# Transformer layer: query-axis softmax attention, SwiGLU feed-forward, four layer norms

A Trainium2 kernel in raw Bass for eight cores, and a series of changes to it. Each change is traced through the code, then its result is given.

Each core takes two batch rows; `build` appends instructions to five per-engine lists, a model clock (`P.tick`, `P.later`) decides where delayed steps enter them, and `flush` emits each list with explicit semaphore waits. In the ramp, `x` tiles go through `xl` and `xn` into the transposed `xnT`, by TensorE through `tp` for five blocks and by transposing DMA for three, and the projections are stored in `qk_d` and `v_d`. Attention scores, exponentials and products with the scaled values form the `side` list, which `run_side` interleaves with the last four projection blocks and with the feed-forward blocks. The feed-forward streams `wgu` tiles, forms SiLU from tanh, keeps `hT` and `wd` resident, and adds the normalised result into `x1` before the store. `wgu`, `th`, `hT`, `wd` and `y4` reuse the bytes of the closed ramp buffers, and the tokens in `xl_idle`, `th_idle`, `hT_idle` and `ramp_idle` together with the ordinary data waits order that reuse.

## The reference

~~~python
import numpy as np
import jax
import jax.numpy as jnp
def _softmax(x, axis=-1):
    return jax.nn.softmax(x, axis=axis)
def _gelu(x):
    return jax.nn.gelu(x, approximate=True)
def _silu(x):
    return jax.nn.silu(x)
def _sigmoid(x):
    return jax.nn.sigmoid(x)
def _layernorm(x, axis=-1, eps=1e-5):
    m = jnp.mean(x, axis=axis, keepdims=True)
    v = jnp.var(x, axis=axis, keepdims=True)
    return (x - m) / jnp.sqrt(v + eps)
def _scatter_add(tgt, idx, src, axis=0):
    return tgt.at[idx].add(src)
def _segment_sum(src, seg, n):
    return jax.ops.segment_sum(src, seg, n)
kernel_name = 'mk_sandwich_d1_jaxref_1024_491c61'
def setup_inputs(seed: int = 0):
    np.random.seed(seed)
    _w = jnp.asarray
    def _L0_attn_setup():
        import jax, jax.numpy as jnp
        import numpy as np
        HEADS = 8
        K_SIZE = 64
        key = jax.random.key(seed)
        k1, k2, k3, k4 = jax.random.split(key, 4)
        B, C, D = (4, 2048, 1024)
        return {'x': jax.random.normal(k1, (B, C, D), dtype=jnp.float32), 'Mq': jax.random.normal(k2, (D, HEADS * K_SIZE), dtype=jnp.float32) * 0.02, 'Mk': jax.random.normal(k3, (D, HEADS * K_SIZE), dtype=jnp.float32) * 0.02, 'Mv': jax.random.normal(k4, (D, 1024), dtype=jnp.float32) * 0.02}
    _L0_attn_in = _L0_attn_setup()
    def _L0_ffn_setup():
        import jax, jax.numpy as jnp
        import numpy as np
        DIM = 1024
        HIDDEN = 3072
        SCALE = 1.0 / 127.0
        def _dequant(w_int, dtype):
            return w_int.astype(dtype) * jnp.asarray(SCALE, dtype)
        key = jax.random.key(seed)
        k_x, k_g, k_u, k_d = jax.random.split(key, 4)
        x = jax.random.normal(k_x, (4, 2048, DIM), dtype=jnp.float32)
        w_gate = jax.random.randint(k_g, (HIDDEN, DIM), -127, 128, dtype=jnp.int32)
        w_up = jax.random.randint(k_u, (HIDDEN, DIM), -127, 128, dtype=jnp.int32)
        w_down = jax.random.randint(k_d, (DIM, HIDDEN), -127, 128, dtype=jnp.int32)
        return {'x': x, 'w_gate': w_gate, 'w_up': w_up, 'w_down': w_down}
    _L0_ffn_in = _L0_ffn_setup()
    _d = {
        "L0_attn_x": _L0_attn_in["x"],
        "L0_attn_Mq": _L0_attn_in["Mq"],
        "L0_attn_Mk": _L0_attn_in["Mk"],
        "L0_attn_Mv": _L0_attn_in["Mv"],
        "L0_ffn_w_gate": _L0_ffn_in["w_gate"],
        "L0_ffn_w_up": _L0_ffn_in["w_up"],
        "L0_ffn_w_down": _L0_ffn_in["w_down"],
    }
    _x0 = _d["L0_attn_x"]
    _d["L0_attn_x"] = jax.random.normal(jax.random.fold_in(jax.random.key(seed), 1), (16, 2048, 1024), dtype=_x0.dtype)
    del _x0
    return _d
def reference(L0_attn_x, L0_attn_Mq, L0_attn_Mk, L0_attn_Mv, L0_ffn_w_gate, L0_ffn_w_up, L0_ffn_w_down):
    def _L0_attn_ref(x, Mq, Mk, Mv):
        import jax, jax.numpy as jnp
        import numpy as np
        HEADS = 8
        K_SIZE = 64
        B, C, _ = x.shape
        H, K = (HEADS, K_SIZE)
        V = Mv.shape[1] // H
        q = (x @ Mq).reshape(B, H, C, K)
        k = (x @ Mk).reshape(B, H, C, K)
        v = (x @ Mv).reshape(B, H, C, V)
        scores = jnp.einsum('bhqk,bhck->bhqc', q, k).reshape(B * H, C, C)
        att = jax.nn.softmax(scores / jnp.sqrt(jnp.float32(K)), axis=1)
        att4 = att.reshape(B, C, H, C)
        out = jnp.einsum('bqhc,bhcd->bqhd', att4, v)
        return out.reshape(B, C, H * V)
    def _L0_ffn_ref(x, w_gate, w_up, w_down):
        import jax, jax.numpy as jnp
        import numpy as np
        DIM = 1024
        HIDDEN = 3072
        SCALE = 1.0 / 127.0
        def _dequant(w_int, dtype):
            return w_int.astype(dtype) * jnp.asarray(SCALE, dtype)
        wg = _dequant(w_gate, x.dtype)
        wu = _dequant(w_up, x.dtype)
        wd = _dequant(w_down, x.dtype)
        gate = jnp.einsum('bsd,hd->bsh', x, wg)
        up = jnp.einsum('bsd,hd->bsh', x, wu)
        h = jax.nn.silu(gate) * up
        return jnp.einsum('bsh,dh->bsd', h, wd)
    x = L0_attn_x
    x = x + _layernorm(_L0_attn_ref(_layernorm(x, axis=-1), L0_attn_Mq, L0_attn_Mk, L0_attn_Mv), axis=-1)
    x = x + _layernorm(_L0_ffn_ref(_layernorm(x, axis=-1), L0_ffn_w_gate, L0_ffn_w_up, L0_ffn_w_down), axis=-1)
    return x
~~~

## The kernel

This version passes the check below.

~~~python
import numpy as np
from contextlib import ExitStack
import concourse.bass as bass
import concourse.mybir as mybir
from concourse.bass_utils import run_bass_kernel_spmd
from concourse.alu_op_type import AluOpType
F32 = mybir.dt.float32
BF16 = mybir.dt.bfloat16
I32 = mybir.dt.int32
AF = mybir.ActivationFunctionType
AL = AluOpType
NB = 2
D = 1024
HID = 3072
NHT = 24
EPS = 1e-5
EPS4 = 1e-5 * (254.0 * 127.0 * 127.0) ** 2
NBLK = 8
NKT = 256
LAG = 2
LEAD = 6.0
QUIET = 5
MM = 0.216
SPACE = 1.6
class Program:
    ENGINES = ("tensor", "scalar", "vector", "gpsimd", "sync")
    def __init__(self, nc, es):
        self.nc, self.es = nc, es
        self.h, self.count = {}, {}
        self.ops = {e: [] for e in self.ENGINES}
        self.now, self.pending, self.order = 0.0, [], 0
        self.beside = lambda share: None
        for e in ("tensor", "scalar", "vector", "gpsimd"):
            self.sem("c_" + e)
    def sem(self, name):
        self.h[name] = self.es.enter_context(self.nc.semaphore(name))
        self.count[name] = 0
        return name
    def put(self, eng, fn, waits, inc=None, amt=1):
        self.ops[eng].append(([w for w in waits if w is not None], fn, inc, amt))
        if inc is None:
            return None
        self.count[inc] += amt
        return (inc, self.count[inc])
    def act(self, fn, *waits):
        return self.put("scalar", fn, waits, "c_scalar")
    def dve(self, fn, *waits):
        return self.put("vector", fn, waits, "c_vector")
    def pool(self, fn, *waits):
        return self.put("gpsimd", fn, waits, "c_gpsimd")
    def mm(self, out, lhsT, rhs, start, stop, waits=(), done=False):
        return self.put(
            "tensor", lambda t: t.matmul(out, lhsT, rhs, start=start, stop=stop),
            waits, "c_tensor" if done else None)
    def dma(self, eng, dst, src, sem, *waits):
        return self.put(eng, lambda e: e.dma_start(dst, src), waits, sem, 16)
    def flip(self, dst, src, sem, *waits):
        return self.put("sync", lambda e: e.dma_start_transpose(dst, src), waits, sem, 16)
    def later(self, delay, fn):
        self.order += 1
        self.pending.append((self.now + delay, self.order, fn))
    def tick(self, cost):
        self.now += cost
        while True:
            due = sorted(p for p in self.pending if p[0] <= self.now)
            if not due:
                return
            self.pending.remove(due[0])
            due[0][2]()
    def spent(self, cost, share):
        self.tick(cost)
        self.beside(share)
    def drain(self):
        while self.pending:
            self.tick(1.0)
    def flush(self):
        with self.nc.Block("main") as block:
            for name in self.ENGINES:
                def body(eng, ops=self.ops[name]):
                    seen = {}
                    for waits, fn, inc, amt in ops:
                        for s, v in waits:
                            if seen.get(s, 0) < v:
                                seen[s] = v
                                eng.wait_ge(self.h[s], v)
                        if fn is None:
                            continue
                        made = fn(eng)
                        if inc is not None:
                            made.then_inc(self.h[inc], amt)
                getattr(block, name)(body)
def build():
    nc = bass.Bass("TRN2", target_bir_lowering=False, dynamic_dma_scratch_size=16384)
    x_hbm = nc.dram_tensor("x", [NB, 2048, D], F32, kind="ExternalInput").ap()
    mq_hbm = nc.dram_tensor("mq", [D, 512], F32, kind="ExternalInput").ap()
    mk_hbm = nc.dram_tensor("mk", [D, 512], F32, kind="ExternalInput").ap()
    mv_hbm = nc.dram_tensor("mv", [D, D], F32, kind="ExternalInput").ap()
    gu_hbm = nc.dram_tensor("gu", [NHT, 128, 2048], I32, kind="ExternalInput").ap()
    wd_hbm = nc.dram_tensor("wd", [NHT, 128, 1024], I32, kind="ExternalInput").ap()
    out_hbm = nc.dram_tensor("out", [NB, 2048, D], F32, kind="ExternalOutput").ap()
    gu_bf = nc.dram_tensor("gu_bf", [NHT, 128, 2048], BF16, kind="Internal").ap()
    qk_d = nc.dram_tensor("qk_d", [16, 128, 3072], BF16, kind="Internal").ap()
    v_d = nc.dram_tensor("v_d", [NB * 16, 128, 1024], BF16, kind="Internal").ap()
    es = ExitStack()
    P = Program(nc, es)
    def sb(name, shape, dt, scope=es):
        return scope.enter_context(nc.sbuf_tensor(name, shape, dt))
    def pt(name, shape, dt):
        return es.enter_context(nc.psum_tensor(name, shape, dt))
    q_xl = [P.sem(f"q_xl{i}") for i in range(4)]
    q_xnT = [P.sem(f"q_xnT{i}") for i in range(8)]
    q_w = [P.sem(f"q_w{i}") for i in range(3)]
    q_qks = [P.sem(f"q_qks{i}") for i in range(NBLK)]
    q_vs = [P.sem(f"q_vs{i}") for i in range(4)]
    q_qk = [P.sem(f"q_qk{i}") for i in range(2)]
    q_v = [P.sem(f"q_v{i}") for i in range(6)]
    q_x1 = [P.sem(f"q_x1{i}") for i in range(8)]
    q_x2T = [P.sem(f"q_x2T{i}") for i in range(8)]
    q_conv = [P.sem(f"q_conv{i}") for i in range(12)]
    q_wgu = [P.sem(f"q_wgu{i}") for i in range(4)]
    q_wd = P.sem("q_wd")
    q_out = [P.sem(f"q_out{i}") for i in range(8)]
    mhalf = sb("mhalf", [128, 2], F32)
    ident = sb("ident", [128, 128], BF16)
    io_p = sb("io_p", [128, 128], F32)
    io_c = sb("io_c", [128, 128], F32)
    bnA = sb("bnA", [128, 48], F32)
    mvA = sb("mvA", [128, 8], F32)
    vfA = sb("vfA", [128, 4], F32)
    rsA = sb("rsA", [128, 4], F32)
    nbA = sb("nbA", [128, 4], F32)
    bnB = sb("bnB", [128, 96], F32)
    mvB = sb("mvB", [128, 16], F32)
    vfB = sb("vfB", [128, 8], F32)
    rsB = sb("rsB", [128, 8], F32)
    nbB = sb("nbB", [128, 8], F32)
    bnC = sb("bnC", [128, 24], F32)
    mvC = sb("mvC", [128, 4], F32)
    vfC = sb("vfC", [128, 2], F32)
    rsC = sb("rsC", [128, 2], F32)
    nbC = sb("nbC", [128, 2], F32)
    accx = sb("accx", [128, 16], F32)
    ssum = sb("ssum", [128, 8], F32)
    rsx = sb("rsx", [128, 8], F32)
    E = [sb(f"E{i}", [128, 2048], BF16) for i in range(4)]
    vt = [sb(f"vt{i}", [128, 1024], BF16) for i in range(6)]
    qk = [sb(f"qk{i}", [128, 3072], BF16) for i in range(2)]
    x1 = [sb(f"x1_{i}", [128, 1024], F32) for i in range(8)]
    y2 = [sb(f"y2_{i}", [128, 1024], F32) for i in range(2)]
    x2 = [sb(f"x2_{i}", [128, 1024], BF16) for i in range(2)]
    x2T = [sb(f"x2T{i}", [128, 8 * 512], BF16) for i in range(2)]
    ramp = ExitStack()
    xl = [sb(f"xl{i}", [128, 1024], F32, ramp) for i in range(4)]
    xn = [sb(f"xn{i}", [128, 1024], BF16, ramp) for i in range(4)]
    wq = sb("wq", [128, 8 * 512], BF16, ramp)
    wk = sb("wk", [128, 8 * 512], BF16, ramp)
    wv = sb("wv", [128, 8 * 1024], BF16, ramp)
    xnT = [sb(f"xnT{i}", [128, 8 * 512], BF16, ramp) for i in range(2)]
    vst = [sb(f"vst{i}", [128, 2048], BF16, ramp) for i in range(4)]
    qst = [sb(f"qst{i}", [128, 2048], BF16, ramp) for i in range(2)]
    kst = [sb(f"kst{i}", [128, 2048], BF16, ramp) for i in range(2)]
    ramp.close()
    wgu = [sb(f"wgu{i}", [128, 2048], BF16) for i in range(4)]
    th = [sb(f"th{i}", [128, 512], F32) for i in range(2)]
    hT = sb("hT", [128, NHT * 512], BF16)
    wd = sb("wd_sb", [128, NHT * 1024], BF16)
    y4 = [sb(f"y4_{i}", [128, 1024], F32) for i in range(2)]
    Op = [pt(f"Op{i}", [128, 1024], F32) for i in range(2)]
    early = ExitStack()
    tp = [early.enter_context(nc.psum_tensor(f"tp{i}", [128, 1024], BF16)) for i in range(2)]
    early.close()
    Sp = pt("Sp", [128, 1024], F32)
    F = [pt(f"F{i}", [128, 512], F32) for i in range(2)]
    const_done = P.dve(lambda v: v.memset(mhalf[:, :], -0.5))
    P.pool(lambda g: g.iota(io_p[:, :], pattern=[[0, 128]], base=0, channel_multiplier=1,
                            allow_small_or_imprecise_dtypes=True))
    io_done = P.pool(lambda g: g.iota(io_c[:, :], pattern=[[1, 128]], base=0, channel_multiplier=0,
                                      allow_small_or_imprecise_dtypes=True))
    ident_done = P.dve(lambda v: v.tensor_tensor(ident[:, :], io_p[:, :], io_c[:, :], AL.is_equal), io_done)
    def ln_stats(src, bn, mv, vf, rs, s, eps, *waits):
        P.dve(lambda v: v.bn_stats(bn[:, 12 * s:12 * s + 6], src[:, 0:512]), *waits)
        t = P.dve(lambda v: v.bn_stats(bn[:, 12 * s + 6:12 * s + 12], src[:, 512:1024]))
        t = P.dve(lambda v: v.bn_aggr(mv[:, 2 * s:2 * s + 2], bn[:, 12 * s:12 * s + 12]), t)
        t = P.dve(lambda v: v.tensor_scalar(
            vf[:, s:s + 1], mv[:, 2 * s + 1:2 * s + 2], eps, None, AL.add), t)
        return P.pool(lambda g: g.tensor_tensor(
            rs[:, s:s + 1], vf[:, s:s + 1], mhalf[:, 0:1], AL.pow), t, const_done)
    def ln_apply(dst, src, mv, rs, s, *waits):
        return P.dve(lambda v: v.tensor_scalar(
            dst[:, :], src[:, :], mv[:, 2 * s:2 * s + 1], rs[:, s:s + 1],
            AL.subtract, AL.mult), *waits)
    def ln_shift(mv, rs, nb, s, ready):
        return P.pool(lambda g: g.tensor_scalar(
            nb[:, s:s + 1], mv[:, 2 * s:2 * s + 1], rs[:, s:s + 1], -1.0, AL.mult, AL.mult), ready)
    def ln_scale(dst, y, rs, nb, s, *waits):
        return P.act(lambda a: a.activation(dst[:, :], y[:, :], AF.Identity, bias=nb[:, s:s + 1],
                                            scale=rs[:, s:s + 1]), *waits)
    def add_tile(xt, y, *waits):
        return P.dve(lambda v: v.tensor_tensor(xt[:, :], xt[:, :], y[:, :], AL.add), *waits)
    xl_tok, xl_free, xn_read, xnT_tok, tp_free, proj_done = {}, {}, {}, {}, {}, {}
    def load_x(T, *waits):
        xl_tok[T] = P.dma("sync", xl[T % 4][:, :],
                          x_hbm[T // 16, 128 * (T % 16):128 * (T % 16 + 1), :],
                          q_xl[T % 4], *waits)
    def ln1(T):
        s, blk, j = T % 4, T // 4, T % 4
        ready = ln_stats(xl[s], bnA, mvA, vfA, rsA, s, EPS, xl_tok[T])
        dst = bass.AP(xnT[blk % 2], 128 * j, [[4096, 128], [512, 8], [1, 128]])
        over = proj_done[blk - 2] if blk >= 2 else None
        if blk < 5:
            ready = ln_shift(mvA, rsA, nbA, s, ready)
        def finish():
            if blk < 5:
                t = ln_scale(xn[T % 4], xl[s], rsA, nbA, s, ready, xn_read[T - 4] if T >= 4 else None)
                P.later(1.2, lambda: turn(t))
            else:
                t = ln_apply(xn[T % 4], xl[s], mvA, rsA, s, ready, xn_read[T - 4])
                xn_read[T] = xnT_tok[T] = P.flip(dst, xn[T % 4][:, :], q_xnT[4 * (blk % 2) + j], t, over)
            xl_free[T] = t
            if T + 4 < 32:
                load_x(T + 4, t, w_tok[0])
        def turn(t):
            bank = tp[T % 2]
            for dt in range(8):
                first = [t, tp_free.get(T - 2), ident_done] if dt == 0 else ()
                done = P.put("tensor", lambda e, dt=dt: e.transpose(
                    bank[:, 128 * dt:128 * (dt + 1)], xn[T % 4][:, 128 * dt:128 * (dt + 1)],
                    ident[:, :]), first, "c_tensor" if dt == 7 else None)
            xn_read[T] = done
            xnT_tok[T] = tp_free[T] = P.act(lambda a: a.copy(dst, bank[:, :]), done, over)
        P.later(2.2, finish)
    evac_n = [0]
    def evac(dst, bank, done, *waits):
        evac_n[0] += 1
        if evac_n[0] % 2:
            return P.dve(lambda v: v.tensor_copy(dst, bank), done, *waits)
        return P.act(lambda a: a.copy(dst, bank), done, *waits)
    bank_free = {}
    qk_stored, v_stored = {}, {}
    def proj_units(blk, banks):
        par = blk % 2
        xT = xnT[par]
        qk_ev, v_ev = {}, {}
        turn = [0]
        def bank():
            turn[0] += 1
            return banks[turn[0] % len(banks)]
        def group(lhs, rhs, ready):
            name, ap = bank()
            done = None
            for dt in range(8):
                first = [bank_free.get(name), *ready] if dt == 0 else ()
                done = P.mm(ap, lhs(dt), rhs(dt), dt == 0, dt == 7, first, done=dt == 7)
                if dt == 3:
                    P.spent(4 * MM, 0.5)
            return name, ap, done
        def qk_unit(which, i):
            w, st = (wq, qst[par]) if which == 0 else (wk, kst[par])
            ready = [w_tok[which], *(xnT_tok[4 * blk + j] for j in range(4))]
            name, ap, done = group(lambda dt: w[:, 512 * dt + 128 * i:512 * dt + 128 * (i + 1)],
                                   lambda dt: xT[:, 512 * dt:512 * (dt + 1)], ready)
            dst = bass.AP(st, 256 * i, [[2048, 128], [1024, 2], [1, 256]])
            prev = [qk_stored[blk - 2]] if blk >= 2 else []
            qk_ev[i] = bank_free[name] = evac(dst, ap, done, *prev)
            if i == 3:
                ev = [qk_ev[n] for n in range(4)]
                row = 2 * blk * 128 * 3072
                if which == 0:
                    P.dma("sync", bass.AP(qk_d.tensor, row, [[3072, 128], [128 * 3072, 2], [1, 1024]]),
                          bass.AP(st, 0, [[2048, 128], [1024, 2], [1, 1024]]), q_qks[blk], *ev)
                    return
                P.dma("sync", bass.AP(qk_d.tensor, row + 1024,
                                      [[3072, 128], [128 * 3072, 2], [1, 1024]]),
                      bass.AP(st, 0, [[2048, 128], [1024, 2], [1, 1024]]), q_qks[blk], *ev)
                for half in range(2):
                    qk_stored[blk] = P.dma(
                        "sync", bass.AP(qk_d.tensor, row + 2048 + 64 * half * 3072,
                                        [[3072, 64], [128 * 3072, 2], [1, 1024]]),
                        bass.AP(st, 64 * (1 - half) * 2048, [[2048, 64], [1024, 2], [1, 1024]]),
                        q_qks[blk], *ev)
        def v_unit(j, c2):
            ready = [w_tok[2], xnT_tok[4 * blk + j]]
            name, ap, done = group(lambda dt: xT[:, 512 * dt + 128 * j:512 * dt + 128 * (j + 1)],
                                   lambda dt: wv[:, 1024 * dt + 512 * c2:1024 * dt + 512 * (c2 + 1)],
                                   ready)
            if j == 3 and c2 == 1:
                proj_done[blk] = done
            half, hh = j % 2, j // 2
            st = vst[2 * par + half]
            dst = bass.AP(st, 1024 * c2 + 128 * hh, [[2048, 128], [256, 4], [1, 128]])
            v_ev[j, c2] = bank_free[name] = evac(dst, ap, done, v_stored.get((blk - 2, half)))
            if hh == 1 and c2 == 1:
                b, k4 = blk // 4, blk % 4
                v_stored[blk, half] = P.dma(
                    "sync", bass.AP(v_d.tensor, (16 * b + half) * 131072 + 256 * k4,
                                    [[1024, 128], [2 * 131072, 8], [1, 256]]),
                    bass.AP(st, 0, [[2048, 128], [256, 8], [1, 256]]), q_vs[2 * par + half],
                    *(v_ev[half + 2 * a, c] for a in range(2) for c in range(2)))
        units = [lambda w=w, i=i: qk_unit(w, i) for w in range(2) for i in range(4)]
        units += [lambda j=j, c=c: v_unit(j, c) for j in range(4) for c in range(2)]
        return units
    qk_tok, v_tok, exp_tok, vs_tok, av_tok = {}, {}, {}, {}, {}
    s_done, op_free, x1_tok, x1_out = {}, {}, {}, {}
    x2T_tok, s_at = {}, [0.0]
    def load_qk(G):
        qk_tok[G] = P.dma("sync", qk[G % 2][:, :], qk_d[G, :, :], q_qk[G % 2],
                          qk_stored[G // 2], s_done.get(16 * (G - 2) + 15))
    def load_v(K):
        b, t = K // 128, K % 16
        stored = [v_stored[4 * b + 2 + p, h] for p in range(2) for h in range(2)]
        v_tok[K] = P.dma("sync", vt[K % 6][:, :], v_d[16 * b + t, :, :], q_v[K % 6],
                         *stored, av_tok.get(K - 6))
    def load_x1(n):
        x1_tok[n] = P.dma("sync", x1[n % 8][:, :],
                          x_hbm[n // 16, 128 * (n % 16):128 * (n % 16 + 1), :], q_x1[n % 8],
                          x1_out[n - 8] if n >= 8 else None)
    def s_unit(K, c):
        G, t = K // 16, K % 16
        s_at[0] = P.now
        if c == 0 and t == 0 and G + 1 < 16:
            load_qk(G + 1)
        buf = qk[G % 2]
        m, half = t // 2, t % 2
        own, other = (1024, 2048) if m % 2 == 0 else (2048, 1024)
        col = 256 * (m // 2) + 128 * half
        free = exp_tok.get((K, 0)) if c else exp_tok.get((K - 1, 1))
        P.mm(Sp[:, 0:512], buf[0:64, own + col:own + col + 128],
             buf[0:64, 512 * c:512 * (c + 1)], True, True, [free, qk_tok[G]] + s_first)
        s_first.clear()
        done = P.mm(Sp[:, 512:1024], buf[64:128, other + col:other + col + 128],
                    buf[64:128, 512 * c:512 * (c + 1)], True, True, done=True)
        if c:
            s_done[K] = done
        e, a = E[K % 4], 2 * (K % 8) + c
        exp_tok[K, c] = P.act(
            lambda s: s.activation(e[:, 1024 * c:1024 * (c + 1)], Sp[:, :], AF.Exp, scale=0.125,
                                   accum_out=accx[:, a:a + 1]), done, av_tok.get(K - 4))
        if c:
            P.later(1.5, lambda: v_scale(K))
    def v_scale(K):
        s, v_ = K % 8, vt[K % 6]
        t = P.dve(lambda v: v.tensor_tensor(ssum[:, s:s + 1], accx[:, 2 * s:2 * s + 1],
                                            accx[:, 2 * s + 1:2 * s + 2], AL.add), exp_tok[K, 1])
        t = P.dve(lambda v: v.reciprocal(rsx[:, s:s + 1], ssum[:, s:s + 1]), t)
        vs_tok[K] = P.dve(lambda v: v.tensor_scalar(v_[:, :], v_[:, :], rsx[:, s:s + 1], None,
                                                    AL.mult), t, v_tok[K])
    def av_unit(K, part):
        G, t = K // 16, K % 16
        e, v_ = E[K % 4], vt[K % 6]
        for h in range(4 * part, 4 * part + 4):
            i, odd = h // 2, h % 2
            col = 1024 * (i // 2) + 512 * odd + 256 * (i % 2)
            for d in range(2):
                waits = []
                if h % 4 == 0 and d == 0:
                    waits = [vs_tok[K]] + (op_free.get((G - 1, part), []) if t == 0 else [])
                end = h % 4 == 3 and d == 1
                tok = P.mm(Op[d][:, 128 * h:128 * (h + 1)], e[:, col + 128 * d:col + 128 * (d + 1)],
                           v_[:, 128 * h:128 * (h + 1)], t == 0 and h % 4 == 0,
                           t == 15 and h % 4 == 3, waits, done=end)
        if t == 11 and part == 0:
            load_x1(2 * G)
            load_x1(2 * G + 1)
        if t == 15:
            unload(G, part, tok)
        if part == 1:
            av_tok[K] = tok
            if K + 6 < NKT:
                load_v(K + 6)
            if t == 15:
                ln2(G)
    def unload(G, c, done):
        lo, hi = 512 * c, 512 * (c + 1)
        busy = ln2_done.get(G - 1, [None, None])
        t0 = P.act(lambda a: a.copy(y2[0][:, lo:hi], Op[0][:, lo:hi]), done, busy[0])
        t1 = P.dve(lambda v: v.tensor_copy(y2[1][:, lo:hi], Op[1][:, lo:hi]), done, busy[1])
        op_free[G, c] = [t0, t1]
    def ln2(G):
        blk, a = G // 2, 2 * (G % 2)
        ready, shift, x1_done = {}, {}, {}
        def stats():
            for d in range(2):
                s = a + d
                ready[d] = ln_stats(y2[d], bnB, mvB, vfB, rsB, s, EPS, op_free[G, 0][d], op_free[G, 1][d])
                shift[d] = ln_shift(mvB, rsB, nbB, s, ready[d])
        def scale(d):
            t = ln_scale(y2[d], y2[d], rsB, nbB, a + d, shift[d])
            P.later(1.2, lambda: residual(d, t))
        def residual(d, t):
            n = 2 * G + d
            x1_done[d] = add_tile(x1[n % 8], y2[d], t, x1_tok[n])
            if d:
                ln2_done[G] = [x1_done[0], x1_done[1]]
                P.later(0.5, stats3)
        def stats3():
            for d in range(2):
                ready[d] = ln_stats(x1[(2 * G + d) % 8], bnB, mvB, vfB, rsB, 4 + a + d, EPS, x1_done[d])
            P.later(3.0, flip)
        def flip():
            for d in range(2):
                n, jj = 2 * G + d, 2 * (G % 2) + d
                t = ln_apply(x2[d], x1[n % 8], mvB, rsB, 4 + a + d, ready[d], x2T_tok.get(n - 2))
                dst = bass.AP(x2T[blk % 2], 128 * jj, [[4096, 128], [512, 8], [1, 128]])
                x2T_tok[n] = P.flip(dst, x2[d][:, :], q_x2T[4 * (blk % 2) + jj], t, up_done.get(blk - 2))
        P.later(1.5, stats)
        P.later(5.0, lambda: scale(0))
        P.later(7.0, lambda: scale(1))
    ln2_done, up_done = {}, {}
    wgu_tok, wgu_read, th_read, gu_free, ln4_done = {}, {}, {}, {}, {}
    def load_wgu(i):
        ht = i % NHT
        wgu_tok[i] = P.dma("sync", wgu[i % 4][:, :], gu_bf[ht, :, :], q_wgu[i % 4],
                           conv_tok[ht // 2], wgu_read.get(i - 4), *(xl_idle if i < 4 else ()))
    def gate_unit(n, ht):
        i = NHT * n + ht
        w, xT = wgu[i % 4], x2T[n % 2]
        for dt in range(8):
            first = [wgu_tok[i], bank_free.get("F0"),
                     *(x2T_tok[4 * n + j] for j in range(4))] if dt == 0 else ()
            done = P.mm(F[0][:, :], w[:, 128 * dt:128 * (dt + 1)], xT[:, 512 * dt:512 * (dt + 1)],
                        dt == 0, dt == 7, first, done=dt == 7)
            if dt == 3:
                P.spent(4 * MM, 0.5)
        t_ = th[i % 2]
        tanh = P.act(lambda s: s.activation(t_[:, :], F[0][:, :], AF.Tanh, scale=1.0 / 254.0),
                     done, th_read.get(i - 2), *(th_idle if i < 2 else ()))
        def finish():
            bank_free["F0"] = gated[i] = P.dve(lambda v: v.scalar_tensor_tensor(
                t_[:, :], t_[:, :], 1.0, F[0][:, :], AL.add, AL.mult), tanh)
        P.later(0.7, finish)
    gated = {}
    def up_unit(n, ht):
        i = NHT * n + ht
        w, xT, t_ = wgu[i % 4], x2T[n % 2], th[i % 2]
        for dt in range(8):
            first = [bank_free.get("F1")] if dt == 0 else ()
            done = P.mm(F[1][:, :], w[:, 1024 + 128 * dt:1024 + 128 * (dt + 1)],
                        xT[:, 512 * dt:512 * (dt + 1)], dt == 0, dt == 7, first, done=dt == 7)
            if dt == 3:
                P.spent(4 * MM, 0.5)
        wgu_read[i] = done
        if ht == NHT - 1:
            up_done[n] = done
        if i + 4 < NHT * NBLK:
            load_wgu(i + 4)
        dst = hT[:, 512 * ht:512 * (ht + 1)]
        bank_free["F1"] = th_read[i] = h_done[i] = P.dve(
            lambda v: v.tensor_tensor(dst, t_[:, :], F[1][:, :], AL.mult), done, gated[i],
            *(hT_idle if i < NHT else ()))
    h_done = {}
    def down_unit(n, j, part):
        half = part // 2
        for ht in range(12 * (part % 2), 12 * (part % 2) + 12):
            first = []
            if ht == 0:
                first = [bank_free[f"F{half}"], h_done[NHT * n + NHT - 2], *wd_tok]
            elif ht == NHT - 1:
                first = [h_done[NHT * n + NHT - 1]]
            tok = P.mm(F[half][:, :], hT[:, 512 * ht + 128 * j:512 * ht + 128 * (j + 1)],
                       wd[:, 1024 * ht + 512 * half:1024 * ht + 512 * (half + 1)],
                       ht == 0, ht == NHT - 1, first, done=ht == NHT - 1)
            if ht % 12 == 5:
                P.spent(6 * MM, 0.5)
        if part % 2:
            half_out(n, j, half, tok)
    def half_out(n, j, half, done):
        m = 4 * n + j
        y, s = y4[m % 2], m % 2
        busy, lo = ln4_done.get(m - 2), 512 * half
        if half == 0:
            t = P.act(lambda a: a.copy(y[:, 0:512], F[0][:, :]), done, busy)
        else:
            t = P.dve(lambda v: v.tensor_copy(y[:, 512:1024], F[1][:, :]), done, busy)
        bank_free[f"F{half}"] = t
        def stats():
            o = 12 * s + 6 * half
            b = P.dve(lambda v: v.bn_stats(bnC[:, o:o + 6], y[:, lo:lo + 512]), t)
            if half:
                b = P.dve(lambda v: v.bn_aggr(mvC[:, 2 * s:2 * s + 2], bnC[:, 12 * s:12 * s + 12]), b)
                b = P.dve(lambda v: v.tensor_scalar(
                    vfC[:, s:s + 1], mvC[:, 2 * s + 1:2 * s + 2], EPS4, None, AL.add), b)
                b = P.pool(lambda g: g.tensor_tensor(
                    rsC[:, s:s + 1], vfC[:, s:s + 1], mhalf[:, 0:1], AL.pow), b, const_done)
                b = ln_shift(mvC, rsC, nbC, s, b)
                P.later(2.5, lambda: scale(b))
        def scale(ready):
            t = ln_scale(y, y, rsC, nbC, s, ready)
            P.later(1.2, lambda: residual(t))
        def residual(t):
            ln4_done[m] = add_tile(x1[m % 8], y, t)
            P.later(1.0, store)
        def store():
            x1_out[m] = P.dma("sync", out_hbm[m // 16, 128 * (m % 16):128 * (m % 16 + 1), :],
                              x1[m % 8][:, :], q_out[m % 8], ln4_done[m])
        P.later(0.8, stats)
    side = [("s", K, c) for K in range(LAG) for c in range(2)]
    for K in range(NKT):
        for c in range(2):
            if K + LAG < NKT:
                side.append(("s", K + LAG, c))
            side.append(("av", K, c))
    side_at = [0]
    def run_side(upto):
        while side_at[0] < min(upto, len(side)):
            kind, K, c = side[side_at[0]]
            if kind == "s" and P.now - s_at[0] < SPACE and upto - side_at[0] < 6:
                return
            (s_unit if kind == "s" else av_unit)(K, c)
            side_at[0] += 1
            P.tick(0.42 if kind == "s" else 0.45)
    w_tok, conv_tok, wd_tok, s_first = {}, {}, [], []
    for T in range(4):
        load_x(T)
    for which, (w, src, cols) in enumerate(((wq, mq_hbm, 512), (wk, mk_hbm, 512), (wv, mv_hbm, 1024))):
        w_tok[which] = P.dma("gpsimd", bass.AP(w, 0, [[8 * cols, 128], [cols, 8], [1, cols]]),
                             bass.AP(src.tensor, 0, [[cols, 128], [128 * cols, 8], [1, cols]]),
                             q_w[which], xl_tok[0])
    for T in range(4):
        ln1(T)
        P.tick(1.75)
    for _ in range(8):
        P.tick(0.5)
    def convert(c, *waits):
        conv_tok[c] = P.dma("gpsimd", gu_bf[2 * c:2 * c + 2, :, :], gu_hbm[2 * c:2 * c + 2, :, :],
                            q_conv[c], *waits)
    wide = [(f"O{i}", Op[i // 2][:, 512 * (i % 2):512 * (i % 2 + 1)]) for i in range(4)]
    narrow = [(f"F{i}", F[i][:, :]) for i in range(2)]
    u0, u1 = proj_units(0, wide), proj_units(1, wide)
    first = u0[0:4] + u1[0:4] + u0[4:8] + u1[4:8] + u0[8:16] + u1[8:16]
    rest = [u for blk in (2, 3) for u in proj_units(blk, wide)]
    early_ln = {24: 8, 25: 9, 26: 10, 27: 11,
                32: 12, 34: 13, 36: 14, 38: 15, 48: 16, 50: 17, 52: 18, 54: 19}
    early_conv = {22: 0, 28: 1, 36: 2, 44: 3, 52: 4}
    later_conv = {(4, 4): 5, (5, 0): 6, (5, 12): 7, (6, 8): 8}
    for u, unit in enumerate(first + rest):
        if u in early_ln:
            ln1(early_ln[u])
        if u == 0:
            for T in range(4, 8):
                ln1(T)
        unit()
        if u in early_conv:
            convert(early_conv[u], ("c_tensor", P.count["c_tensor"]))
        P.tick(4 * MM)
    for c in range(2):
        op_free[-1, c] = [bank_free[f"O{c}"], bank_free[f"O{2 + c}"]]
    s_first += [tp_free[18], tp_free[19]]
    load_qk(0)
    for K in range(6):
        load_v(K)
    main = [0.0]
    def beside_proj(share):
        main[0] += share
        if main[0] > QUIET:
            run_side(int(4 * (32 + LEAD) * (main[0] - QUIET) / (64 - QUIET)))
    P.beside = beside_proj
    for blk in range(4, 8):
        for u, unit in enumerate(proj_units(blk, narrow)):
            if u % 3 == 0 and u < 12 and blk < 7:
                ln1(4 * (blk + 1) + u // 3)
            unit()
            if (blk, u) in later_conv:
                convert(later_conv[blk, u], ("c_tensor", P.count["c_tensor"]))
            if blk == 7 and u == 4:
                xl_idle = [xl_free[T] for T in range(28, 32)]
                for i in range(4):
                    load_wgu(i)
            P.spent(4 * MM, 0.5)
    th_idle = [xn_read[T] for T in range(28, 32)]
    hT_idle = [proj_done[7]]
    ramp_idle = [proj_done[7], qk_stored[6], qk_stored[7], *(v_stored[b, h] for b in (6, 7) for h in range(2))]
    def load_wd(c, *waits):
        src = bass.AP(wd_hbm.tensor, 2 * c * 131072, [[1024, 128], [131072, 2], [1, 1024]])
        dst = bass.AP(wd, 2 * c * 1024, [[NHT * 1024, 128], [1024, 2], [1, 1024]])
        wd_tok[:] = [P.dma("gpsimd", dst, src, q_wd, *ramp_idle, *waits)]
    first_block = {1: lambda *w: convert(9, *w), 4: lambda *w: convert(10, *w), 7: lambda *w: convert(11, *w)}
    for c in range(12):
        first_block[9 + c] = lambda *w, c=c: load_wd(c, *w)
    UNITS = 2 * NHT + 16
    main = [0.0]
    def beside_ffn(share):
        main[0] += share
        run_side(int(4 * (32 * (1 + main[0] / UNITS) + LEAD)))
    P.beside = beside_ffn
    for n in range(NBLK):
        for ht in range(NHT):
            for unit in (gate_unit, up_unit):
                unit(n, ht)
                P.spent(4 * MM, 0.5)
            if n == 0 and ht in first_block:
                first_block[ht](("c_tensor", P.count["c_tensor"]))
        for j in range(4):
            for part in range(4):
                down_unit(n, j, part)
                P.spent(6 * MM, 0.5)
    P.drain()
    for i in range(8):
        P.put("sync", None, [(q_out[i], P.count[q_out[i]])])
    P.flush()
    es.close()
    return nc
_CACHE = {}
def kernel(L0_attn_x, L0_attn_Mq, L0_attn_Mk, L0_attn_Mv,
           L0_ffn_w_gate, L0_ffn_w_up, L0_ffn_w_down):
    x = np.ascontiguousarray(np.asarray(L0_attn_x, dtype=np.float32))
    mq = np.ascontiguousarray(np.asarray(L0_attn_Mq, dtype=np.float32))
    mk = np.ascontiguousarray(np.asarray(L0_attn_Mk, dtype=np.float32))
    mv = np.ascontiguousarray(np.asarray(L0_attn_Mv, dtype=np.float32))
    wg = np.asarray(L0_ffn_w_gate, dtype=np.int32).reshape(NHT, 128, 8, 128)
    wu = np.asarray(L0_ffn_w_up, dtype=np.int32).reshape(NHT, 128, 8, 128)
    gu = np.ascontiguousarray(np.stack([wg, wu], axis=1).transpose(0, 4, 1, 3, 2)).reshape(NHT, 128, 2048)
    wd = np.asarray(L0_ffn_w_down, dtype=np.int32).reshape(D, NHT, 128)
    wd = np.ascontiguousarray(wd.transpose(1, 2, 0))
    if "nc" not in _CACHE:
        _CACHE["nc"] = build()
    nc = _CACHE["nc"]
    in_maps = []
    for c in range(8):
        in_maps.append({
            "x": x[NB * c:NB * (c + 1)],
            "mq": mq, "mk": mk, "mv": mv, "gu": gu, "wd": wd,
        })
    res = run_bass_kernel_spmd(nc, in_maps, core_ids=list(range(8)))
    return np.concatenate([r["out"] for r in res.results], axis=0)
~~~

## The check

Each version is built for the chip and then run in the instruction-level simulator with its race detector on. The run must end, and the outputs must be finite and agree with the reference within bounds. A version can fail by a data race (a PSUM bank conflict among them), a semaphore race, a deadlock, NaN or inf, wrong values, a read of memory that it has not written, or a refusal by the build. The simulator fills memory that was never written with NaN and refuses most reads of bytes that still belong to an earlier tile.

## Change 1, to the kernel above

~~~diff
--- before.py
+++ after.py
@@ -197,7 +197,7 @@
                                             scale=rs[:, s:s + 1]), *waits)
     def add_tile(xt, y, *waits):
         return P.dve(lambda v: v.tensor_tensor(xt[:, :], xt[:, :], y[:, :], AL.add), *waits)
-    xl_tok, xl_free, xn_read, xnT_tok, tp_free, proj_done = {}, {}, {}, {}, {}, {}
+    xl_tok, xl_free, xn_tok, xn_read, xnT_tok, tp_free, proj_done = {}, {}, {}, {}, {}, {}, {}
     def load_x(T, *waits):
         xl_tok[T] = P.dma("sync", xl[T % 4][:, :],
                           x_hbm[T // 16, 128 * (T % 16):128 * (T % 16 + 1), :],
@@ -205,30 +205,36 @@
     def ln1(T):
         s, blk, j = T % 4, T // 4, T % 4
         ready = ln_stats(xl[s], bnA, mvA, vfA, rsA, s, EPS, xl_tok[T])
-        dst = bass.AP(xnT[blk % 2], 128 * j, [[4096, 128], [512, 8], [1, 128]])
-        over = proj_done[blk - 2] if blk >= 2 else None
+        busy = xn_read[T - 4] if T >= 4 else None
         if blk < 5:
             ready = ln_shift(mvA, rsA, nbA, s, ready)
         def finish():
             if blk < 5:
-                t = ln_scale(xn[T % 4], xl[s], rsA, nbA, s, ready, xn_read[T - 4] if T >= 4 else None)
-                P.later(1.2, lambda: turn(t))
+                t = xn_tok[T] = ln_scale(xn[s], xl[s], rsA, nbA, s, ready, busy)
             else:
-                t = ln_apply(xn[T % 4], xl[s], mvA, rsA, s, ready, xn_read[T - 4])
-                xn_read[T] = xnT_tok[T] = P.flip(dst, xn[T % 4][:, :], q_xnT[4 * (blk % 2) + j], t, over)
+                t = ln_apply(xn[s], xl[s], mvA, rsA, s, ready, busy)
+                xn_read[T] = xnT_tok[T] = P.flip(xnT_part(T), xn[s][:, :], q_xnT[4 * (blk % 2) + j],
+                                                 t, proj_done[blk - 2])
             xl_free[T] = t
             if T + 4 < 32:
                 load_x(T + 4, t, w_tok[0])
-        def turn(t):
-            bank = tp[T % 2]
-            for dt in range(8):
-                first = [t, tp_free.get(T - 2), ident_done] if dt == 0 else ()
-                done = P.put("tensor", lambda e, dt=dt: e.transpose(
-                    bank[:, 128 * dt:128 * (dt + 1)], xn[T % 4][:, 128 * dt:128 * (dt + 1)],
-                    ident[:, :]), first, "c_tensor" if dt == 7 else None)
-            xn_read[T] = done
-            xnT_tok[T] = tp_free[T] = P.act(lambda a: a.copy(dst, bank[:, :]), done, over)
         P.later(2.2, finish)
+    def xnT_part(T):
+        return bass.AP(xnT[T // 4 % 2], 128 * (T % 4), [[4096, 128], [512, 8], [1, 128]])
+    def turn(T):
+        bank, dst = tp[T % 2], xnT_part(T)
+        for dt in range(8):
+            first = [xn_tok[T], tp_free.get(T - 2), ident_done] if dt == 0 else ()
+            done = P.put("tensor", lambda e, dt=dt: e.transpose(
+                bank[:, 128 * dt:128 * (dt + 1)], xn[T % 4][:, 128 * dt:128 * (dt + 1)],
+                ident[:, :]), first, "c_tensor" if dt == 7 else None)
+        xn_read[T] = done
+        over = proj_done[T // 4 - 2] if T >= 8 else None
+        if T in (2, 3):
+            t = P.dve(lambda v: v.tensor_copy(dst, bank[:, :]), done, over)
+        else:
+            t = P.act(lambda a: a.copy(dst, bank[:, :]), done, over)
+        xnT_tok[T] = tp_free[T] = t
     evac_n = [0]
     def evac(dst, bank, done, *waits):
         evac_n[0] += 1
@@ -511,33 +517,40 @@
     w_tok, conv_tok, wd_tok, s_first = {}, {}, [], []
     for T in range(4):
         load_x(T)
-    for which, (w, src, cols) in enumerate(((wq, mq_hbm, 512), (wk, mk_hbm, 512), (wv, mv_hbm, 1024))):
+    def load_w(which, w, src, cols, *waits):
         w_tok[which] = P.dma("gpsimd", bass.AP(w, 0, [[8 * cols, 128], [cols, 8], [1, cols]]),
                              bass.AP(src.tensor, 0, [[cols, 128], [128 * cols, 8], [1, cols]]),
-                             q_w[which], xl_tok[0])
+                             q_w[which], *waits)
+    load_w(0, wq, mq_hbm, 512, xl_tok[0])
     for T in range(4):
         ln1(T)
         P.tick(1.75)
-    for _ in range(8):
-        P.tick(0.5)
+    load_w(1, wk, mk_hbm, 512)
+    load_w(2, wv, mv_hbm, 1024)
+    for T in range(4):
+        P.tick(1.0)
+        turn(T)
     def convert(c, *waits):
         conv_tok[c] = P.dma("gpsimd", gu_bf[2 * c:2 * c + 2, :, :], gu_hbm[2 * c:2 * c + 2, :, :],
                             q_conv[c], *waits)
     wide = [(f"O{i}", Op[i // 2][:, 512 * (i % 2):512 * (i % 2 + 1)]) for i in range(4)]
     narrow = [(f"F{i}", F[i][:, :]) for i in range(2)]
     u0, u1 = proj_units(0, wide), proj_units(1, wide)
-    first = u0[0:4] + u1[0:4] + u0[4:8] + u1[4:8] + u0[8:16] + u1[8:16]
+    first = u0[0:8] + u1[0:8] + u0[8:16] + u1[8:16]
     rest = [u for blk in (2, 3) for u in proj_units(blk, wide)]
-    early_ln = {24: 8, 25: 9, 26: 10, 27: 11,
-                32: 12, 34: 13, 36: 14, 38: 15, 48: 16, 50: 17, 52: 18, 54: 19}
-    early_conv = {22: 0, 28: 1, 36: 2, 44: 3, 52: 4}
-    later_conv = {(4, 4): 5, (5, 0): 6, (5, 12): 7, (6, 8): 8}
+    norm_at = {0: 4, 1: 5, 2: 6, 3: 7, 13: 8, 14: 9, 15: 10, 16: 11,
+               25: 12, 26: 13, 27: 14, 28: 15, 34: 16, 36: 17, 38: 18, 40: 19}
+    turn_at = {24: 8, 25: 9, 26: 10, 27: 11, 33: 12, 34: 13, 35: 14, 36: 15, 49: 16, 51: 17, 53: 18, 55: 19}
+    early_conv = {22: 0, 30: 1, 40: 2, 50: 3}
+    later_conv = {(4, 12): 4, (5, 6): 5, (6, 0): 6, (6, 6): 7, (6, 12): 8, (7, 2): 9}
     for u, unit in enumerate(first + rest):
-        if u in early_ln:
-            ln1(early_ln[u])
-        if u == 0:
+        if u == 8:
             for T in range(4, 8):
-                ln1(T)
+                turn(T)
+        if u in turn_at:
+            turn(turn_at[u])
+        if u in norm_at:
+            ln1(norm_at[u])
         unit()
         if u in early_conv:
             convert(early_conv[u], ("c_tensor", P.count["c_tensor"]))
@@ -573,9 +586,9 @@
         src = bass.AP(wd_hbm.tensor, 2 * c * 131072, [[1024, 128], [131072, 2], [1, 1024]])
         dst = bass.AP(wd, 2 * c * 1024, [[NHT * 1024, 128], [1024, 2], [1, 1024]])
         wd_tok[:] = [P.dma("gpsimd", dst, src, q_wd, *ramp_idle, *waits)]
-    first_block = {1: lambda *w: convert(9, *w), 4: lambda *w: convert(10, *w), 7: lambda *w: convert(11, *w)}
+    first_block = {2: lambda *w: convert(10, *w), 5: lambda *w: convert(11, *w)}
     for c in range(12):
-        first_block[9 + c] = lambda *w, c=c: load_wd(c, *w)
+        first_block[7 + 4 * c // 3] = lambda *w, c=c: load_wd(c, *w)
     UNITS = 2 * NHT + 16
     main = [0.0]
     def beside_ffn(share):
~~~

The change splits `turn` out of `ln1`, calls both from new position tables, copies tiles 2 and 3 out of `tp` on the vector engine, and reorders the weight loads, conversions and first projection units. Two things are to be checked: whether every `ln1` and `turn` call finds its `xn_tok`, `xn_read` and `proj_done` entries already recorded, and whether each `conv_tok` entry exists before `load_wgu` reads it.

`turn` reads `xn_tok[T]`, which `finish` writes 2.2 after `ln1`. The four opening `ln1` calls leave the clock at 7.0, and the first `P.tick(1.0)` passes tile 3's due time of 7.45. A unit then advances 1.728, and each later `turn` stands five or more positions after its `ln1`. `ln1` reads `xn_read[T - 4]` when called: tiles 4, 8, 12 and 16 enter it at positions 0, 13, 25 and 34, after tiles 0, 4, 8 and 12 turned in the opening loop and at 8, 24 and 33. `proj_done[0]`, `[1]` and `[2]` are recorded at 23, 31 and 47, before the turns at 24, 33 and 49. Every entry exists when read.

Conversions 0 to 9 come from `early_conv` and `later_conv`, 10 and 11 from `first_block`, each once and on its own `q_conv`. The first reader of 9, `load_wgu(18)`, is called at `ht` 14, after `(7, 2)`. `load_wgu(20)` and `load_wgu(22)` are called at `ht` 16 and 18, after conversions 10 and 11 were recorded at 2 and 5.

Verdict: it passes the check.

Result: the version passed the check.

## Change 2, to the kernel above

~~~diff
--- before.py
+++ after.py
@@ -151,7 +151,7 @@
     x2T = [sb(f"x2T{i}", [128, 8 * 512], BF16) for i in range(2)]
     ramp = ExitStack()
     xl = [sb(f"xl{i}", [128, 1024], F32, ramp) for i in range(4)]
-    xn = [sb(f"xn{i}", [128, 1024], BF16, ramp) for i in range(4)]
+    xn = [sb(f"xn{i}", [128, 1024], BF16, ramp) for i in range(3)]
     wq = sb("wq", [128, 8 * 512], BF16, ramp)
     wk = sb("wk", [128, 8 * 512], BF16, ramp)
     wv = sb("wv", [128, 8 * 1024], BF16, ramp)
@@ -211,11 +211,11 @@
             ready = ln_shift(mvA, rsA, nbA, s, ready)
         def finish():
             if blk < 5:
-                t = ln_scale(xn[T % 4], xl[s], rsA, nbA, s, ready, xn_read[T - 4] if T >= 4 else None)
+                t = ln_scale(xn[T % 3], xl[s], rsA, nbA, s, ready, xn_read.get(T - 3))
                 P.later(1.2, lambda: turn(t))
             else:
-                t = ln_apply(xn[T % 4], xl[s], mvA, rsA, s, ready, xn_read[T - 4])
-                xn_read[T] = xnT_tok[T] = P.flip(dst, xn[T % 4][:, :], q_xnT[4 * (blk % 2) + j], t, over)
+                t = ln_apply(xn[T % 3], xl[s], mvA, rsA, s, ready, xn_read[T - 3])
+                xn_read[T] = xnT_tok[T] = P.flip(dst, xn[T % 3][:, :], q_xnT[4 * (blk % 2) + j], t, over)
             xl_free[T] = t
             if T + 4 < 32:
                 load_x(T + 4, t, w_tok[0])
@@ -224,7 +224,7 @@
             for dt in range(8):
                 first = [t, tp_free.get(T - 2), ident_done] if dt == 0 else ()
                 done = P.put("tensor", lambda e, dt=dt: e.transpose(
-                    bank[:, 128 * dt:128 * (dt + 1)], xn[T % 4][:, 128 * dt:128 * (dt + 1)],
+                    bank[:, 128 * dt:128 * (dt + 1)], xn[T % 3][:, 128 * dt:128 * (dt + 1)],
                     ident[:, :]), first, "c_tensor" if dt == 7 else None)
             xn_read[T] = done
             xnT_tok[T] = tp_free[T] = P.act(lambda a: a.copy(dst, bank[:, :]), done, over)
@@ -566,7 +566,7 @@
                 for i in range(4):
                     load_wgu(i)
             P.spent(4 * MM, 0.5)
-    th_idle = [xn_read[T] for T in range(28, 32)]
+    th_idle = [xn_read[29], xn_read[30], xn_read[31]]
     hT_idle = [proj_done[7]]
     ramp_idle = [proj_done[7], qk_stored[6], qk_stored[7], *(v_stored[b, h] for b in (6, 7) for h in range(2))]
     def load_wd(c, *waits):
~~~

The change cuts `xn` from four buffers to three, indexes it by `T % 3` throughout, and shortens `th_idle` to tiles 29 to 31. Two things are to be checked: whether `xn_read` already holds tile `T - 3` whenever `finish` emits `ln_scale` for tile `T`, and whether `th` and `hT`, at their place over the smaller ramp, are written only after the last reads there.

Tiles 4 to 7 enter `ln1` together at `u == 0`, so their `finish` calls share one due time, 2.2 later. Half a unit advances 0.864; the third tick reaches 2.592 and runs all four in order. For these tiles `xn_read[T]` is written only by `turn`, which each `finish` schedules 1.2 later still. Tiles 4, 5 and 6 look up tiles 1, 2 and 3, which have turned. Tile 7 looks up tile 4, whose `turn` is pending, so `xn_read.get(T - 3)` returns `None` and `put` drops it.

`xn[7 % 3]` and `xn[4 % 3]` are both `xn[1]`. ScalarE's `ln_scale` for tile 7 writes it having waited on tensor work only through tile 3's transposes, while tile 4's transposes are queued 20 projection matmuls later. The write and those reads are unordered: a data race on `xn[1]`, in which tile 4's rows can be lost.

`th[0]` and `th[1]` cover `xn[0]` and `xn[1]`, last read by the flips of tiles 30 and 31, both in `th_idle`; `hT` waits on `proj_done[7]`. That place holds.

Verdict: it fails with a data race.

Result: the version failed with a data race.

~~~text
RaceCondition: Single-core race (core 0)
WRITE(xn1) without proper synchronization with prior op READ(xn1) which is PE instruction #53, but this WRITE is only synchronized with PE instructions through #32.
Prior Instruction I-106 :  PE Matmult out=[dt.bfloat16@tp0_set:[[1024, 128], [1, 128]]] in=[dt.bfloat16@ident_set:[[128, 128], [1, 128]], dt.bfloat16@xn1_set:[[1024, 128], [1, 128]]] start_tensor_calc=True stop_tensor_calc=True is_transpose=True tile_size=(128, 128) tile_position=(0, 0) 
Current Instruction I-12382 : ACT Activation out=[dt.bfloat16@xn1_set:[[1024, 128], [1, 1024]]] in=[dt.float32@xl3_set:[[1024, 128], [1, 1024]], dt.float32@nbA_set+3:[[4, 128], [1, 1]], dt.float32@rsA_set+3:[[4, 128], [1, 1]], 0] func=ActivationFunctionType.Identity  update:S[c_scalar]++1
~~~

## Change 3, to the kernel above

~~~diff
--- before.py
+++ after.py
@@ -559,40 +559,43 @@
             if u % 3 == 0 and u < 12 and blk < 7:
                 ln1(4 * (blk + 1) + u // 3)
             unit()
-            if (blk, u) in later_conv:
-                convert(later_conv[blk, u], ("c_tensor", P.count["c_tensor"]))
+            if u == 8:
+                convert(blk + 1, ("c_tensor", P.count["c_tensor"]))
             if blk == 7 and u == 4:
                 xl_idle = [xl_free[T] for T in range(28, 32)]
                 for i in range(4):
                     load_wgu(i)
-            P.spent(4 * MM, 0.5)
-    th_idle = [xn_read[T] for T in range(28, 32)]
+            P.tick(8 * MM)
+            at = 16 * (blk - 4) + u + 1 - QUIET
+            if at > 0:
+                run_side(int(4 * (32 + LEAD) * at / (64 - QUIET)))
+    th_idle = [xn_read[29], xn_read[30], xn_read[31]]
     hT_idle = [proj_done[7]]
     ramp_idle = [proj_done[7], qk_stored[6], qk_stored[7], *(v_stored[b, h] for b in (6, 7) for h in range(2))]
-    def load_wd(c, *waits):
+    for c in range(9, 12):
+        convert(c, proj_done[7])
+    for c in range(12):
         src = bass.AP(wd_hbm.tensor, 2 * c * 131072, [[1024, 128], [131072, 2], [1, 1024]])
         dst = bass.AP(wd, 2 * c * 1024, [[NHT * 1024, 128], [1024, 2], [1, 1024]])
-        wd_tok[:] = [P.dma("gpsimd", dst, src, q_wd, *ramp_idle, *waits)]
-    first_block = {1: lambda *w: convert(9, *w), 4: lambda *w: convert(10, *w), 7: lambda *w: convert(11, *w)}
-    for c in range(12):
-        first_block[9 + c] = lambda *w, c=c: load_wd(c, *w)
+        t = P.dma("gpsimd", dst, src, q_wd, *ramp_idle)
+    wd_tok.append(t)
     UNITS = 2 * NHT + 16
-    main = [0.0]
-    def beside_ffn(share):
-        main[0] += share
-        run_side(int(4 * (32 * (1 + main[0] / UNITS) + LEAD)))
-    P.beside = beside_ffn
     for n in range(NBLK):
+        u = 0
+        def beside(cost):
+            P.tick(cost)
+            f = n + u / UNITS
+            run_side(int(4 * (32 * (1 + f) + LEAD)))
         for ht in range(NHT):
             for unit in (gate_unit, up_unit):
                 unit(n, ht)
-                P.spent(4 * MM, 0.5)
-            if n == 0 and ht in first_block:
-                first_block[ht](("c_tensor", P.count["c_tensor"]))
+                u += 1
+                beside(8 * MM)
         for j in range(4):
             for part in range(4):
                 down_unit(n, j, part)
-                P.spent(6 * MM, 0.5)
+                u += 1
+                beside(12 * MM)
     P.drain()
     for i in range(8):
         P.put("sync", None, [(q_out[i], P.count[q_out[i]])])
~~~

The change paces side work by explicit `run_side` calls after each unit, leaves `beside_proj` installed, issues conversions 5 to 8 later and 9 to 11 and the `wd` loads earlier, and drops tile 28 from `th_idle`. Two things are to be checked: whether the side work has recorded every `x2T_tok` entry of a block before `gate_unit` reads it, and whether the flip of tile 28 out of `xn[0]` ends before `th[0]` is written.

`ln2(1)` is called by `av_unit(31, 1)`, entry 131 of `side`. The explicit call after projection unit 57, counted from 0, asks for 136 entries. `run_side` returns early only at an `s` entry, here of even index, with fewer than six left, so 132 are done. Six units of 2.592 and at least 16 side ticks of 0.42 follow, over 22 together. `ln2` needs 7.0 + 1.2 + 0.5 + 3.0 = 11.7, and four overshoots below 1.728 keep it under 18.7. In later blocks `beside` reaches the like entry by unit 56; eight down units advance 31.1 against a bound of 22.1. `beside_proj` asks for fewer entries than these calls and adds nothing. Each block's `x2T_tok` entries exist when read.

Tile 28 lies in `xn[0]`, the bytes of `th[0]`. Its flip's token is also `xnT_tok[28]`, which block 7's first `qk_unit` waits on in the tensor queue. The gate matmuls stand behind that wait, and tanh waits on their `done`, so the flip ends before `th[0]` is written.

Verdict: it passes the check.

Result: the version passed the check.

## Change 4, on top of change 1

~~~diff
--- before.py
+++ after.py
@@ -22,6 +22,7 @@
 QUIET = 5
 MM = 0.216
 SPACE = 1.6
+CONV = 12
 class Program:
     ENGINES = ("tensor", "scalar", "vector", "gpsimd", "sync")
     def __init__(self, nc, es):
@@ -99,7 +100,7 @@
     wd_hbm = nc.dram_tensor("wd", [NHT, 128, 1024], I32, kind="ExternalInput").ap()
     out_hbm = nc.dram_tensor("out", [NB, 2048, D], F32, kind="ExternalOutput").ap()
     gu_bf = nc.dram_tensor("gu_bf", [NHT, 128, 2048], BF16, kind="Internal").ap()
-    qk_d = nc.dram_tensor("qk_d", [16, 128, 3072], BF16, kind="Internal").ap()
+    qk_d = nc.dram_tensor("qk_d", [16, 128, 2048], BF16, kind="Internal").ap()
     v_d = nc.dram_tensor("v_d", [NB * 16, 128, 1024], BF16, kind="Internal").ap()
     es = ExitStack()
     P = Program(nc, es)
@@ -116,8 +117,10 @@
     q_v = [P.sem(f"q_v{i}") for i in range(6)]
     q_x1 = [P.sem(f"q_x1{i}") for i in range(8)]
     q_x2T = [P.sem(f"q_x2T{i}") for i in range(8)]
-    q_conv = [P.sem(f"q_conv{i}") for i in range(12)]
+    q_conv = [P.sem(f"q_conv{i}") for i in range(6)]
+    q_keep = [P.sem(f"q_keep{i}") for i in range(NHT)]
     q_wgu = [P.sem(f"q_wgu{i}") for i in range(4)]
+    q_wgc = [P.sem(f"q_wgc{i}") for i in range(4)]
     q_wd = P.sem("q_wd")
     q_out = [P.sem(f"q_out{i}") for i in range(8)]
     mhalf = sb("mhalf", [128, 2], F32)
@@ -270,20 +273,10 @@
             qk_ev[i] = bank_free[name] = evac(dst, ap, done, *prev)
             if i == 3:
                 ev = [qk_ev[n] for n in range(4)]
-                row = 2 * blk * 128 * 3072
-                if which == 0:
-                    P.dma("sync", bass.AP(qk_d.tensor, row, [[3072, 128], [128 * 3072, 2], [1, 1024]]),
-                          bass.AP(st, 0, [[2048, 128], [1024, 2], [1, 1024]]), q_qks[blk], *ev)
-                    return
-                P.dma("sync", bass.AP(qk_d.tensor, row + 1024,
-                                      [[3072, 128], [128 * 3072, 2], [1, 1024]]),
-                      bass.AP(st, 0, [[2048, 128], [1024, 2], [1, 1024]]), q_qks[blk], *ev)
-                for half in range(2):
-                    qk_stored[blk] = P.dma(
-                        "sync", bass.AP(qk_d.tensor, row + 2048 + 64 * half * 3072,
-                                        [[3072, 64], [128 * 3072, 2], [1, 1024]]),
-                        bass.AP(st, 64 * (1 - half) * 2048, [[2048, 64], [1024, 2], [1, 1024]]),
-                        q_qks[blk], *ev)
+                row = 2 * blk * 128 * 2048 + 1024 * which
+                qk_stored[blk] = P.dma(
+                    "sync", bass.AP(qk_d.tensor, row, [[2048, 128], [128 * 2048, 2], [1, 1024]]),
+                    bass.AP(st, 0, [[2048, 128], [1024, 2], [1, 1024]]), q_qks[blk], *ev)
         def v_unit(j, c2):
             ready = [w_tok[2], xnT_tok[4 * blk + j]]
             name, ap, done = group(lambda dt: xT[:, 512 * dt + 128 * j:512 * dt + 128 * (j + 1)],
@@ -309,8 +302,11 @@
     s_done, op_free, x1_tok, x1_out = {}, {}, {}, {}
     x2T_tok, s_at = {}, [0.0]
     def load_qk(G):
-        qk_tok[G] = P.dma("sync", qk[G % 2][:, :], qk_d[G, :, :], q_qk[G % 2],
-                          qk_stored[G // 2], s_done.get(16 * (G - 2) + 15))
+        buf, ready = qk[G % 2], [qk_stored[G // 2], s_done.get(16 * (G - 2) + 15)]
+        P.dma("sync", buf[:, 0:2048], qk_d[G, :, :], q_qk[G % 2], *ready)
+        for lo in (0, 64):
+            qk_tok[G] = P.dma("sync", buf[lo:lo + 64, 2048:3072], qk_d[G, 64 - lo:128 - lo, 1024:2048],
+                              q_qk[G % 2], *ready)
     def load_v(K):
         b, t = K // 128, K % 16
         stored = [v_stored[4 * b + 2 + p, h] for p in range(2) for h in range(2)]
@@ -415,8 +411,15 @@
     wgu_tok, wgu_read, th_read, gu_free, ln4_done = {}, {}, {}, {}, {}
     def load_wgu(i):
         ht = i % NHT
-        wgu_tok[i] = P.dma("sync", wgu[i % 4][:, :], gu_bf[ht, :, :], q_wgu[i % 4],
-                           conv_tok[ht // 2], wgu_read.get(i - 4), *(xl_idle if i < 4 else ()))
+        spill = [conv_tok[i - 4]] if CONV <= i - 4 < NHT else []
+        if CONV <= i < NHT:
+            wgu_tok[i] = P.dma("gpsimd", wgu[i % 4][:, :], gu_hbm[ht, :, :], q_wgc[i % 4],
+                               wgu_read[i - 4], *spill)
+        else:
+            wgu_tok[i] = P.dma("sync", wgu[i % 4][:, :], gu_bf[ht, :, :], q_wgu[i % 4],
+                               conv_tok[ht], wgu_read.get(i - 4), *spill, *(xl_idle if i < 4 else ()))
+    def keep_wgu(i):
+        conv_tok[i] = P.dma("sync", gu_bf[i, :, :], wgu[i % 4][:, :], q_keep[i], wgu_tok[i])
     def gate_unit(n, ht):
         i = NHT * n + ht
         w, xT = wgu[i % 4], x2T[n % 2]
@@ -430,6 +433,8 @@
         t_ = th[i % 2]
         tanh = P.act(lambda s: s.activation(t_[:, :], F[0][:, :], AF.Tanh, scale=1.0 / 254.0),
                      done, th_read.get(i - 2), *(th_idle if i < 2 else ()))
+        if CONV <= i < NHT:
+            keep_wgu(i)
         def finish():
             bank_free["F0"] = gated[i] = P.dve(lambda v: v.scalar_tensor_tensor(
                 t_[:, :], t_[:, :], 1.0, F[0][:, :], AL.add, AL.mult), tanh)
@@ -531,8 +536,8 @@
         P.tick(1.0)
         turn(T)
     def convert(c, *waits):
-        conv_tok[c] = P.dma("gpsimd", gu_bf[2 * c:2 * c + 2, :, :], gu_hbm[2 * c:2 * c + 2, :, :],
-                            q_conv[c], *waits)
+        conv_tok[2 * c] = conv_tok[2 * c + 1] = P.dma(
+            "gpsimd", gu_bf[2 * c:2 * c + 2, :, :], gu_hbm[2 * c:2 * c + 2, :, :], q_conv[c], *waits)
     wide = [(f"O{i}", Op[i // 2][:, 512 * (i % 2):512 * (i % 2 + 1)]) for i in range(4)]
     narrow = [(f"F{i}", F[i][:, :]) for i in range(2)]
     u0, u1 = proj_units(0, wide), proj_units(1, wide)
@@ -541,8 +546,8 @@
     norm_at = {0: 4, 1: 5, 2: 6, 3: 7, 13: 8, 14: 9, 15: 10, 16: 11,
                25: 12, 26: 13, 27: 14, 28: 15, 34: 16, 36: 17, 38: 18, 40: 19}
     turn_at = {24: 8, 25: 9, 26: 10, 27: 11, 33: 12, 34: 13, 35: 14, 36: 15, 49: 16, 51: 17, 53: 18, 55: 19}
-    early_conv = {22: 0, 30: 1, 40: 2, 50: 3}
-    later_conv = {(4, 12): 4, (5, 6): 5, (6, 0): 6, (6, 6): 7, (6, 12): 8, (7, 2): 9}
+    early_conv = {22: 0, 34: 1, 46: 2}
+    later_conv = {(4, 14): 3, (5, 12): 4, (6, 10): 5}
     for u, unit in enumerate(first + rest):
         if u == 8:
             for T in range(4, 8):
@@ -586,7 +591,7 @@
         src = bass.AP(wd_hbm.tensor, 2 * c * 131072, [[1024, 128], [131072, 2], [1, 1024]])
         dst = bass.AP(wd, 2 * c * 1024, [[NHT * 1024, 128], [1024, 2], [1, 1024]])
         wd_tok[:] = [P.dma("gpsimd", dst, src, q_wd, *ramp_idle, *waits)]
-    first_block = {2: lambda *w: convert(10, *w), 5: lambda *w: convert(11, *w)}
+    first_block = {}
     for c in range(12):
         first_block[7 + 4 * c // 3] = lambda *w, c=c: load_wd(c, *w)
     UNITS = 2 * NHT + 16
~~~

The change narrows `qk_d` and builds the swapped key halves in `load_qk`, and casts gate and up tiles 12 to 23 straight into `wgu`, with `keep_wgu` storing them to `gu_bf`. Two things are to be checked: whether each `wgu` slot is refilled only after its matmuls and its `keep_wgu` store finish, and whether `qk_tok` covers all three loads with the halves placed as `s_unit` expects.

Tiles 12 to 23 of the first block are cast into `wgu[i % 4]` on `q_wgc`, and `gate_unit` then calls `keep_wgu(i)`, which waits on `wgu_tok[i]`. `up_unit` calls `load_wgu(i + 4)` afterwards, so `wgu_read[i]` and `conv_tok[i]` are both recorded. Loads 16 to 23 take `conv_tok` 12 to 19 as `spill` in the gpsimd branch; loads 24 to 27 take 20 to 23 in the other. Both branches also wait on `wgu_read`. Loads 12 to 15 replace tiles 8 to 11, which have no store. Each `q_keep` from 12 to 23 counts one store to 16, so a slot is refilled after its matmuls and its store.

`load_qk` puts three DMAs on `q_qk[G % 2]`, and the last value of `qk_tok[G]` counts 48 per load. The Trainium skill, "DMA: Bandwidth & Descriptors", says only the full increment means landed data; the buffer's next load waits on `s_done`, so counts never mix. `lo` 0 copies key rows 64 to 127 into partitions 0 to 63 and `lo` 64 the reverse, the swap `s_unit` reads at 2048.

Verdict: it passes the check.

Result: the version passed the check.

## Change 5, to the kernel above

~~~diff
--- before.py
+++ after.py
@@ -151,7 +151,7 @@
     x2T = [sb(f"x2T{i}", [128, 8 * 512], BF16) for i in range(2)]
     ramp = ExitStack()
     xl = [sb(f"xl{i}", [128, 1024], F32, ramp) for i in range(4)]
-    xn = [sb(f"xn{i}", [128, 1024], BF16, ramp) for i in range(4)]
+    xn = [sb(f"xn{i}", [128, 1024], BF16, ramp) for i in range(3)]
     wq = sb("wq", [128, 8 * 512], BF16, ramp)
     wk = sb("wk", [128, 8 * 512], BF16, ramp)
     wv = sb("wv", [128, 8 * 1024], BF16, ramp)
@@ -211,11 +211,11 @@
             ready = ln_shift(mvA, rsA, nbA, s, ready)
         def finish():
             if blk < 5:
-                t = ln_scale(xn[T % 4], xl[s], rsA, nbA, s, ready, xn_read[T - 4] if T >= 4 else None)
+                t = ln_scale(xn[T % 3], xl[s], rsA, nbA, s, ready, xn_read.get(T - 3))
                 P.later(1.2, lambda: turn(t))
             else:
-                t = ln_apply(xn[T % 4], xl[s], mvA, rsA, s, ready, xn_read[T - 4])
-                xn_read[T] = xnT_tok[T] = P.flip(dst, xn[T % 4][:, :], q_xnT[4 * (blk % 2) + j], t, over)
+                t = ln_apply(xn[T % 3], xl[s], mvA, rsA, s, ready, xn_read[T - 3])
+                xn_read[T] = xnT_tok[T] = P.flip(dst, xn[T % 3][:, :], q_xnT[4 * (blk % 2) + j], t, over)
             xl_free[T] = t
             if T + 4 < 32:
                 load_x(T + 4, t, w_tok[0])
@@ -566,7 +566,7 @@
                 for i in range(4):
                     load_wgu(i)
             P.spent(4 * MM, 0.5)
-    th_idle = [xn_read[T] for T in range(28, 32)]
+    th_idle = [xn_read[29], xn_read[30], xn_read[31]]
     hT_idle = [proj_done[7]]
     ramp_idle = [proj_done[7], qk_stored[6], qk_stored[7], *(v_stored[b, h] for b in (6, 7) for h in range(2))]
     def load_wd(c, *waits):
~~~

The change cuts `xn` to three buffers, uses `T % 3` in `finish`, and shortens `th_idle` to tiles 29 to 31, leaving the transposes in `turn` as printed. Two things are to be checked: whether the `xn` index in `turn` names the existing buffer that `finish` wrote for that tile, and whether `xn_read` holds tile `T - 3` when `finish` emits `ln_scale` for tile `T`.

`xn` holds `xn[0]`, `xn[1]` and `xn[2]`. `finish` writes tile `T` to `xn[T % 3]`, while the transposes in `turn` read `xn[T % 4]`. The two agree for tiles 0, 1 and 2. For tile 3 `finish` writes `xn[0]` and `turn` names `xn[3]`, which is past the end of the list. The expression stands inside a lambda, so `P.put` only stores it; `flush` evaluates it at `made = fn(eng)`, starting with the tensor list. There 24 transposes of tiles 0 to 2 are emitted, and the next entry indexes `xn[3]`. Python refuses the index and the build ends.

At `u == 0` tiles 4 to 7 enter `ln1` without a tick between them, and their `finish` calls run in one tick. For tile 7 `xn_read.get(T - 3)` asks for tile 4 before its `turn` has run, and gives `None`. Its `ln_scale` overwrites tile 4's rows in `xn[1]` with no wait on tile 4's transposes, a race once `turn` reads `xn[T % 3]`. That second fault needs a run to appear, and `flush` stops before there is a program.

Verdict: the build refuses it.

Result: the version was refused by the build.

~~~text
IndexError: list index out of range
  line 599, in build: P.flush()
  line 91, in flush: getattr(block, name)(body)
  line 88, in body: made = fn(eng)
  line 227, in <lambda>: bank[:, 128 * dt:128 * (dt + 1)], xn[T % 4][:, 128 * dt:128 * (dt + 1)],
~~~
